# A change to a kernel

A Trainium2 kernel in raw Bass. Each change is traced through the code before it is run; then its result is given, and at the end why.

## The inputs

From the reference program:

~~~python
kernel_name = 'mk_perceiver_d1_seqx_r8_4521a3'
~~~

The reference program's inputs, by name, type and shape:

~~~text
x: float32 [1, 128, 512]
ctx_4096: float32 [1, 2048, 512]
L0_xattn_Wq: float32 [512, 4096]
L0_xattn_Wk: float32 [512, 1024]
L0_xattn_Wv: float32 [512, 1024]
L0_xattn_Wo: float32 [4096, 512]
L0_xattn_q_norm_w: float32 [128]
L0_xattn_k_norm_w: float32 [128]
L0_attn_in_proj_w: float32 [10304, 512]
L0_attn_conv_weight: float32 [6144, 4]
L0_attn_conv_bias: float32 [6144]
L0_attn_dt_bias: float32 [64]
L0_attn_A_log: float32 [64]
L0_attn_D: float32 [64]
L0_attn_norm_weight: float32 [4096]
L0_attn_out_proj_w: float32 [512, 4096]
L0_ffn_weight: float32 [512, 512]
L0_ffn_bias: float32 [512]
L0_ffn_lora_A: float32 [3, 16, 512]
L0_ffn_lora_B: float32 [3, 512, 16]
L0_ffn_lora_start_indices: int32 [4]
~~~

## The kernel

This version passes the check below. Parts that the changes do not touch are left out, as marked.

~~~python
from contextlib import ExitStack
import numpy as np
import concourse.bass as bass
from concourse import mybir
F32 = mybir.dt.float32
F32R = mybir.dt.float32r
I32 = mybir.dt.int32
ALU = mybir.AluOpType
ACT = mybir.ActivationFunctionType
AX = mybir.AxisListType
P = 128
Q = 128
CTX = 2048
KV = CTX + Q
DM = 512
DC = DM // P
HD = 128
HEADS, GROUPS = 32, 8
HPG = HEADS // GROUPS
TILES = KV // P
CHUNK = 512
CHUNKS = CTX // CHUNK
PARTS = CHUNKS + 1
SCORE_BANKS = 7
KT_BATCH = 4
KT_BATCHES = -(-TILES // KT_BATCH)
KN_SLOTS = 2 * KT_BATCH
RMS_EPS = 1e-6
MH, MP, MN, MG = 64, 64, 128, 8
MI = MH * MP
GW = MI // MG
GH = MH // MG
CONV = MI + 2 * MG * MN
TAPS = 4
XBC_TILES = CONV // P
X_TILES = MI // P
BLK = 512
BC_BLKS = 2 * MG * MN // BLK
TPB = BLK // P
LN_EPS = 1e-5
ADAPTERS, RANK = 3, 16
AR = ADAPTERS * RANK
def perceiver_program(nc, x, ctx_t, wq, wkv, wo, q_norm, k_norm, w_xbc, w_gate, w_dt, conv_w, conv_b,
                      dt_bias, a_log, d_skip, norm_w, w_out, ffn_w, ffn_b, lora_a, lora_b, starts, picks, out):
    st = ExitStack()
    with st:
        def sem(name):
            return st.enter_context(nc.semaphore(name))
        def sb(name, shape, dt=F32):
            return st.enter_context(nc.sbuf_tensor(name, shape, dt))
# ... lines 51 to 66 left out
        bank = [st.enter_context(nc.psum_tensor(f"bank{n}", [P, 512], F32)) for n in range(8)]
        at = ExitStack()
        def asb(name, shape, dt=F32):
            return at.enter_context(nc.sbuf_tensor(name, shape, dt))
# ... lines 71 to 119 left out
        after = sb("after", [P, P], F32R)
# ... lines 121 to 189 left out
        kn_ok = sem("kn_ok")
        v_hi_ok = sem("v_hi_ok")
        v_lo_ok = sem("v_lo_ok")
        k_tp = sem("k_tp")
        kt_hi_ok = sem("kt_hi_ok")
        kt_lo_ok = sem("kt_lo_ok")
        p_tp = sem("p_tp")
        pt_hi_ok = sem("pt_hi_ok")
# ... lines 198 to 204 left out
        pool_step = sem("pool_step")
        act_step = sem("act_step")
        w_in_in = [sem(f"w_in_in{n}") for n in range(8)]
        small2_in = sem("small2_in")
        norm_in = sem("norm_in")
        ffn_in = sem("ffn_in")
        xnt_ok = sem("xnt_ok")
        xnt_hi_ok = sem("xnt_hi_ok")
        xnt_lo_ok = sem("xnt_lo_ok")
        wg_hi_ok = sem("wg_hi_ok")
        wg_lo_ok = sem("wg_lo_ok")
        dt_done = sem("dt_done")
        blk_done = sem("blk_done")
        tap0_ok = sem("tap0_ok")
        taps_ok = sem("taps_ok")
        conv_ok = sem("conv_ok")
        x_tp = sem("x_tp")
        xs_ok = sem("xs_ok")
        gate_ok = sem("gate_ok")
        gatew_ok = sem("gatew_ok")
        sp_act = sem("sp_act")
        sp_dve = sem("sp_dve")
        dt_ok = sem("dt_ok")
        cb_done = sem("cb_done")
        gm_ok = sem("gm_ok")
        seg_ok = sem("seg_ok")
        seg_lo_ok = sem("seg_lo_ok")
        a_split = sem("a_split")
        seg_done = sem("seg_done")
        dec_ok = sem("dec_ok")
        mix_ok = sem("mix_ok")
        dtx_ok = sem("dtx_ok")
        xd_ok = sem("xd_ok")
        y_done = sem("y_done")
        y_ok = sem("y_ok")
        g_ms_ok = sem("g_ms_ok")
        g_rs_ok = sem("g_rs_ok")
        yn_ok = sem("yn_ok")
        y_tp = sem("y_tp")
        yt_ok = sem("yt_ok")
        op_done = sem("op_done")
        res_final = sem("res_final")
        la_done = sem("la_done")
        lt_ok = sem("lt_ok")
        ffn_done = sem("ffn_done")
        fin_ok = sem("fin_ok")
        out_done = sem("out_done")
        LOOPED = GROUPS - 2
        SMALL_LOADS, FFN_LOADS = 6, 6
        BIG = [("bc", n) for n in range(BC_BLKS)]
        for t in range(MG + 3):
            BIG += [("x", t), ("gate", t)] if t < MG else []
            BIG += [("out", t - 3)] if t >= 3 else []
        N_SC = HPG * CHUNKS
        N_EX = HPG * PARTS
        HALF = CHUNK // 2
        HALVES = CTX // HALF
        block = st.enter_context(nc.Block())
        q_bank, out_bank, key_bank = bank[2], bank[6], bank[7]
        def exp_bank(more, j):
            return bank[j % 2] if more else bank[2 + j % 4]
        def pt(more, j):
            if more or j % 4 < 2:
                return pt_hi[j % 2][:, :], pt_lo[j % 2][:, :]
            return wq_hi[:, j % 2, :], wq_lo[:, j % 2, :]
        FIRST_KV_BANKS = (1, 3, 4, 5, 6)
        def kv_bank(p, j):
            return bank[FIRST_KV_BANKS[j % 5]] if isinstance(p, int) and p == 0 else bank[3 + j % 3]
        def wo_bank(h):
            return bank[5 + h % 2]
        SCORE_ORDER = [1, 2, 0] + list(range(3, HPG * CHUNKS))
        EARLY = 5
        def exps_before(n):
            return n // CHUNKS * PARTS + n % CHUNKS + 1
        def big_buffer(kind, k):
            return w_in[BIG.index((kind, k)) % 8]
        def conv_tile(c, t):
            return X_TILES + TPB * c + t if c < BC_BLKS else TPB * (c - BC_BLKS) + t
        def conv_bank(c):
            return bank[(2, 3, 6, 0)[c]] if c < BC_BLKS else bank[2]
        def blocks_to(kind, k):
            at = BIG.index((kind, k))
            return sum(name != "out" for name, _ in BIG[:at + 1])
        def batch_tiles(b):
            return range(KT_BATCH * b, min(KT_BATCH * b + KT_BATCH, TILES))
        FILL = (14, 16, 10)
        @block.sync
        def _(sp):
            sp.dma_start(wkv_raw[:, :, :], wkv[0]).then_inc(wkv_in, 16)
            for n in range(HALVES):
                sp.dma_start(probs[:, :, n * HALF:(n + 1) * HALF], ctx_t[:, :, n * HALF:(n + 1) * HALF])\
                    .then_inc(ctx_in[n], 16)
                if n == 1:
                    sp.dma_start(res[:, :], x).then_inc(x_in, 16)
                if n == 3:
                    sp.dma_start(wx_raw[:, :, :], wq[0]).then_inc(wx_in, 16)
                    sp.dma_start(qkw[:, 0:1], q_norm).then_inc(small_in, 16)
                    sp.dma_start(qkw[:, 1:2], k_norm).then_inc(small_in, 16)
            for dst, src in ((wdt[:, :, :], w_dt), (cw[:, :, :], conv_w), (cb[:, :], conv_b),
                             (dtb[:, :], dt_bias.broadcast_to([P, MH])), (alog[:, :], a_log.broadcast_to([P, MH])),
                             (dskip[:, :], d_skip.broadcast_to([P, MH]))):
                sp.dma_start(dst, src).then_inc(small2_in, 16)
            sp.wait_ge(wq_ok, 1)
            sp.dma_start(wx_raw[:, :, :], wq[1]).then_inc(wx_in, 16)
            def load(dst, src, g, done):
                src = src[g] if isinstance(g, int) else src[bass.ds(g, 1)].rearrange("g p c n -> p (g c) n")
                sp.dma_start(dst[:, :, :], src).then_inc(done, 16)
            def group(i, more, more_q):
                if more:
                    sp.wait_ge(wkv_ok, i + 1)
                    load(wkv_raw, wkv, i + 1, wkv_in)
                    sp.wait_ge(wq_ok, i + 2)
                else:
                    sp.wait_ge(wo_ok, i)
                load(wx_raw, wo, i, wx_in)
                if more_q:
                    sp.wait_ge(wo_ok, i + 1)
                    load(wx_raw, wq, i + 2, wx_in)
            with sp.Fori(0, LOOPED) as i:
                group(i, True, True)
            group(LOOPED, True, False)
            group(LOOPED + 1, False, False)
            sp.wait_ge(kv_done, TILES * GROUPS)
            sources = {"bc": lambda k: w_xbc[MG + k], "x": lambda k: w_xbc[k], "gate": lambda k: w_gate[k],
                       "out": lambda k: w_out[k]}
            def load_big(m):
                kind, k = BIG[m]
                if m >= 8:
                    kind_before, k_before = BIG[m - 8]
                    if kind_before == "out":
                        sp.wait_ge(op_done, k_before + 1)
                    elif kind_before == "gate":
                        sp.wait_ge(wg_lo_ok, DC * (k_before + 1))
                    else:
                        sp.wait_ge(blk_done, blocks_to(kind_before, k_before))
                sp.dma_start(w_in[m % 8][:, :, :], sources[kind](k)).then_inc(w_in_in[m % 8], 16)
# ... lines 341 to 354 left out
        def _(pool):
            steps = [0]
            def link(ins):
                steps[0] += 1
                ins.then_inc(pool_step, 1)
                pool.wait_ge(pool_step, steps[0])
# ... lines 361 to 368 left out
            def layernorm_root(n):
                pool.wait_ge(ln_var, n)
                nc.gpsimd.tensor_tensor(rstd[:, :], mv[:, 1:2], neghalf[:, 0:1], ALU.pow).then_inc(ln_rs, 1)
            def flat(t):
                return t[:, :, :].rearrange("p c n -> p (c n)")
            def split_wkv(p):
                pool.wait_ge(wkv_in, p * 16 + 16)
                pool.wait_ge(kv_done, p * TILES)
                r, h, l = flat(wkv_raw), flat(wkv_hi), flat(wkv_lo)
                nc.gpsimd.tensor_tensor(h, r, zero1[:, 0:1].broadcast_to([P, DC * 2 * HD]), ALU.add).then_inc(wkv_hi_ok, 1)
                pool.wait_ge(wkv_hi_ok, p + 1)
                nc.gpsimd.tensor_tensor(l, r, h, ALU.subtract).then_inc(wkv_ok, 1)
            def lo_quarter(hi_ok, count, k, hi, lo, done):
                pool.wait_ge(hi_ok, count + (k + 1))
                part = nc.gpsimd.tensor_tensor(lo[:, k, :], wx_raw[:, k, :], hi[:, k, :], ALU.subtract)
                if k == 3:
                    part.then_inc(done, 1)
            def key_root(p, j):
                pool.wait_ge(k_ms_ok, p * TILES + (j + 1))
                nc.gpsimd.tensor_tensor(k_rs[:, j:j + 1], k_ms[:, j:j + 1], rms_eps[:, 0:1], ALU.add).then_inc(k_rs_ok, 1)
                pool.wait_ge(k_rs_ok, p * (2 * TILES) + (2 * j + 1))
                nc.gpsimd.tensor_tensor(k_rs[:, j:j + 1], k_rs[:, j:j + 1], neghalf[:, 0:1], ALU.pow).then_inc(k_rs_ok, 1)
            def query_root(p):
                pool.wait_ge(q_ms_ok, p + 1)
                nc.gpsimd.tensor_tensor(q_rs[:, :], q_ms[:, :], inv_hd[:, :], ALU.mult).then_inc(q_rs_ok, 1)
                pool.wait_ge(q_rs_ok, p * 3 + 1)
                nc.gpsimd.tensor_tensor(q_rs[:, :], q_rs[:, :], rms_eps[:, :], ALU.add).then_inc(q_rs_ok, 1)
                pool.wait_ge(q_rs_ok, p * 3 + 2)
                nc.gpsimd.tensor_tensor(q_rs[:, :], q_rs[:, :], neghalf[:, 0:HPG], ALU.pow).then_inc(q_rs_ok, 1)
# ... lines 398 to 406 left out
            def group(i, more, more_q):
                if more:
                    split_wkv(i + 1)
                for j in range(TILES):
                    if more:
                        key_root(i + 1, j)
                        if j == 2:
                            query_root(i + 1)
                    if 3 <= j < 7:
                        lo_quarter(wo_hi_ok, i * 4, j - 3, wo_hi, wo_lo, wo_ok)
                    if 13 <= j and more_q:
                        lo_quarter(wq_hi_ok, i * 4 + 8, j - 13, wq_hi, wq_lo, wq_ok)
            with pool.Fori(0, LOOPED) as i:
# ... lines 420 to 431 left out
            def segments_lo(g):
                if g >= 2:
                    pool.wait_ge(seg_done, 2 * (g - 1))
                nc.gpsimd.tensor_tensor(seg_lo[g % 2][:, :, :],
                                        a_lo[:, g * GH:(g + 1) * GH].unsqueeze(2).broadcast_to([P, GH, P]),
                                        upto[:, :].unsqueeze(1).broadcast_to([P, GH, P]), ALU.mult).then_inc(seg_lo_ok, 1)
            def group_inputs(g):
                x3 = xs[:, g * GW:(g + 1) * GW].rearrange("p (h d) -> p h d", h=GH)
                pool.wait_ge(xs_ok, g + 1)
                if g >= 2:
                    pool.wait_ge(y_done, g - 1)
                    pool.wait_ge(y_ok, g - 1)
                nc.gpsimd.tensor_tensor(dtx[g % 2][:, :].rearrange("p (h d) -> p h d", h=GH), x3,
                                        dt[:, g * GH:(g + 1) * GH].unsqueeze(2).broadcast_to([P, GH, MP]),
                                        ALU.mult).then_inc(dtx_ok, 1)
                nc.gpsimd.tensor_tensor(xd[g % 2][:, :].rearrange("p (h d) -> p h d", h=GH), x3,
                                        dskip[:, g * GH:(g + 1) * GH].unsqueeze(2).broadcast_to([P, GH, MP]),
                                        ALU.mult).then_inc(xd_ok, 1)
            def group_root(g):
                r = slice(g, g + 1)
                pool.wait_ge(g_ms_ok, g + 1)
                link(nc.gpsimd.tensor_scalar(g_rs[:, r], g_ms[:, r], 1.0 / GW, LN_EPS, ALU.mult, ALU.add))
                nc.gpsimd.tensor_tensor(g_rs[:, r], g_rs[:, r], neghalf[:, 0:1], ALU.pow).then_inc(g_rs_ok, 1)
            def gate_lo(g, chunks):
                w = big_buffer("gate", g)
                for k in chunks:
                    pool.wait_ge(wg_hi_ok, DC * g + k + 1)
                    nc.gpsimd.tensor_tensor(wg_lo[:, k, :], w[:, k, :], wg_hi[:, k, :], ALU.subtract).then_inc(wg_lo_ok, 1)
            gate_lo(0, range(DC))
            for t in range(MG + 2):
                if 1 <= t <= MG:
                    group_inputs(t - 1)
                if t < MG:
                    segments_lo(t)
                if t + 1 < MG:
                    gate_lo(t + 1, range(2))
                if t >= 2:
                    group_root(t - 2)
                if t + 1 < MG:
                    gate_lo(t + 1, range(2, DC))
            layernorm_root(3)
        @block.scalar
        def _(act):
            def hi_part(dst, src, done):
                nc.scalar.activation(dst, src, ACT.Copy).then_inc(done, 1)
            def key_squares(p, j):
                act.wait_ge(kv_done, p * TILES + (j + 1))
                if not (isinstance(p, int) and j == 0):
                    act.wait_ge(k_ms_ok, p * TILES + j)
                nc.scalar.activation(junk[:, :], kv_bank(p, j)[:, 0:HD], ACT.Square, scale=HD ** -0.5,
                                     accum_out=k_ms[:, j:j + 1]).then_inc(k_ms_ok, 1)
            def values_hi(p, j):
                hi_part(v_hi[:, j, :], kv_bank(p, j)[:, HD:2 * HD], v_hi_ok)
            def keys_hi(p, b):
                t = batch_tiles(b)
                act.wait_ge(k_tp, p * KT_BATCHES + (b + 1))
                hi_part(kt_hi[:, t.start * P:t.stop * P], key_bank[:, 0:len(t) * P], kt_hi_ok)
            def queries_raw(p):
                act.wait_ge(q_done, p + 1)
                nc.scalar.activation(q_raw[:, :, :].rearrange("p h d -> p (h d)"), q_bank[:, :], ACT.Copy)\
                    .then_inc(q_raw_ok, 1)
            def queries_hi(p):
                act.wait_ge(qt_ok, p + 1)
                hi_part(qt_hi[:, :], q_tmp[:, :, :].rearrange("p h d -> p (h d)"), qt_hi_ok)
            def exps_hi(i, j, more):
                act.wait_ge(p_tp, i * TILES + (j + 1))
                slots = 2 if more else 4
                if j >= slots:
                    act.wait_ge(pv_done, i * TILES + (j - slots + 1))
                hi_part(pt(more, j)[0], exp_bank(more, j)[:, :], pt_hi_ok)
            def hi_quarter(k, hi, done):
                hi_part(hi[:, k, :], wx_raw[:, k, :], done)
            def context_hi(n):
                act.wait_ge(ctx_in[n], 16)
                hi_part(kv_hi[:, :, n * HALF:(n + 1) * HALF], probs[:, :, n * HALF:(n + 1) * HALF], ctx_hi_ok)
            act.wait_ge(wkv_in, 16)
            hi_part(wkv_hi[:, :, :], wkv_raw[:, :, :], wkv_hi_ok)
            context_hi(0)
            context_hi(1)
            for j in range(TILES):
                if j == 12:
                    queries_raw(0)
                key_squares(0, j)
                values_hi(0, j)
                if j % 2 == 0 and j // 2 + 2 < HALVES:
                    context_hi(j // 2 + 2)
                if j == 3:
                    act.wait_ge(ln_tp, 1)
                    hi_part(kv_hi[:, :, CTX:KV], bank[0][:, :].rearrange("p (c n) -> p c n", c=DC), xt_hi_ok)
                if j >= 6 and (j - 6) % KT_BATCH == 0:
                    keys_hi(0, (j - 6) // KT_BATCH)
                if j == 16:
                    queries_hi(0)
                if j in (3, 5, 7, 8):
                    if j == 3:
                        act.wait_ge(wx_in, 16)
                    hi_quarter((3, 5, 7, 8).index(j), wq_hi, wq_hi_ok)
            keys_hi(0, 3)
            keys_hi(0, 4)
            act.wait_ge(wx_in, 32)
            for k in range(4):
                hi_quarter(k, wq_hi, wq_hi_ok)
            def group(i, more, more_q):
                for h in range(HPG):
                    act.wait_ge(max_ok, i * HPG + (h + 1))
                    for c in range(PARTS):
                        if c < CHUNKS:
                            src, dst = bank[(CHUNKS * h + c) % SCORE_BANKS][:, :], probs[:, h, c * CHUNK:(c + 1) * CHUNK]
                        else:
                            src, dst = key_bank[:, h * P:(h + 1) * P], probs[:, h, CTX:KV]
                        nc.scalar.activation(dst, src, ACT.Exp, bias=neg_max[:, h:h + 1],
                                             accum_out=part_sum[:, h, c:c + 1]).then_inc(exp_ok, 1)
                if more:
                    queries_raw(i + 1)
                exps_hi(i, 0, more)
                if more:
                    key_squares(i + 1, 0)
                for j in range(TILES):
                    if j + 1 < TILES:
                        exps_hi(i, j + 1, more)
                        if more:
                            key_squares(i + 1, j + 1)
                    if more or j + 1 == TILES:
                        act.wait_ge(pv_done, i * TILES + (j + 1))
                    if j + 1 == TILES:
                        hi_part(o_hi[:, :], out_bank[:, :], o_hi_ok)
                    if more:
                        if j >= 1:
                            act.wait_ge(kn_ok, i * TILES + (TILES + j + 1))
                        if j + 1 == TILES:
                            keys_hi(i + 1, 4)
                        values_hi(i + 1, j)
                        if j == 7:
                            queries_hi(i + 1)
                        if j in (5, 9, 13, 15):
                            keys_hi(i + 1, 3 if j == 15 else (j - 5) // KT_BATCH)
                    if 1 <= j <= 4:
                        if j == 1:
                            act.wait_ge(wx_in, i * 32 + (48 if more else 32))
                            act.wait_ge(wo_done, i * HPG + 1)
                        hi_quarter(j - 1, wo_hi, wo_hi_ok)
                    if more_q and 11 <= j <= 14:
                        if j == 11:
                            act.wait_ge(wx_in, i * 32 + 64)
                            act.wait_ge(q_done, i + 2)
                        hi_quarter(j - 11, wq_hi, wq_hi_ok)
            with act.Fori(0, LOOPED) as i:
                group(i, True, True)
            group(LOOPED, True, False)
            group(LOOPED + 1, False, False)
            act.wait_ge(small2_in, 16 * SMALL_LOADS)
            act.wait_ge(res_ok, HPG * GROUPS + 1)
            nc.scalar.activation(neg_a[:, :], alog[:, :], ACT.Exp).then_inc(sp_act, 1)
            act.wait_ge(ln_tp, 2)
            nc.scalar.activation(xnt[:, :, :].rearrange("p c n -> p (c n)"), bank[0][:, :], ACT.Copy).then_inc(xnt_ok, 1)
            hi_part(xnt_hi[:, :, :].rearrange("p c n -> p (c n)"), bank[0][:, :], xnt_hi_ok)
            act.wait_ge(sp_dve, 2)
            nc.scalar.activation(sp_t[:, 2, :], sp_t[:, 1, :], ACT.Exp).then_inc(sp_act, 1)
            act.wait_ge(sp_dve, 3)
            nc.scalar.activation(sp_t[:, 4, :], sp_t[:, 3, :], ACT.Ln).then_inc(sp_act, 1)
            def last_tap(c):
                act.wait_ge(blk_done, blocks_to("bc", c) if c < BC_BLKS else blocks_to("x", c - BC_BLKS))
                if c >= 2:
                    act.wait_ge(conv_ok, c - 1)
                for t in range(TPB):
                    k = conv_tile(c, t)
                    last = nc.scalar.activation(cacc[c % 2][:, t, :], conv_bank(c)[:, t * P:(t + 1) * P], ACT.Identity,
                                                scale=cw[:, k, TAPS - 1:TAPS], bias=cb[:, k:k + 1])
                last.then_inc(tap0_ok, 1)
            def conv_silu(c):
                act.wait_ge(taps_ok, c + 1)
                if c < BC_BLKS:
                    dst = bc_t[:, TPB * c:TPB * (c + 1), :]
                else:
                    g = c - BC_BLKS
                    if g >= 2:
                        act.wait_ge(x_tp, g - 1)
                    dst = xc_t[g % 2][:, :, :]
                nc.scalar.activation(dst, cacc[c % 2][:, :, :], ACT.Silu).then_inc(conv_ok, 1)
            def gate_hi(g):
                m = BIG.index(("gate", g))
                act.wait_ge(w_in_in[m % 8], 16 * (m // 8 + 1))
                if g >= 1:
                    act.wait_ge(blk_done, blocks_to("gate", g - 1))
                for k in range(DC):
                    hi_part(wg_hi[:, k, :], w_in[m % 8][:, k, :], wg_hi_ok)
            def gate_silu(g):
                act.wait_ge(blk_done, blocks_to("gate", g))
                if g >= 2:
                    act.wait_ge(gatew_ok, g - 1)
                nc.scalar.activation(sg[g % 2][:, :], bank[3][:, :], ACT.Silu).then_inc(gate_ok, 1)
# ... lines 623 to 627 left out
            for t in range(MG + 3):
# ... lines 629 to 632 left out
                if 1 <= t <= MG:
                    g = t - 1
                    for half in range(2):
                        act.wait_ge(seg_done, 2 * g + half + 1)
                        if g >= 2 and half == 0:
                            act.wait_ge(y_done, g - 1)
                        nc.scalar.activation(dec[g % 2][:, 4 * half:4 * half + 4, :].rearrange("p h n -> p (h n)"),
# ... lines 640 to 666 left out
        def _(dve):
            steps = [0]
            def link(ins):
                steps[0] += 1
                ins.then_inc(dve_step, 1)
                dve.wait_ge(dve_step, steps[0])
            def lo_part(dst, src, hi, done):
                nc.vector.tensor_tensor(dst, src, hi, ALU.subtract).then_inc(done, 1)
            def layernorm(n):
                link(nc.vector.bn_stats(stats[:, :], res[:, :]))
                link(nc.vector.bn_aggr(mv[:, :], stats[:, :]))
                nc.vector.tensor_scalar(mv[:, 1:2], mv[:, 1:2], LN_EPS, None, ALU.add).then_inc(ln_var, 1)
                dve.wait_ge(ln_rs, n)
                nc.vector.tensor_scalar(xn[:, :], res[:, :], mv[:, 0:1], rstd[:, 0:1], ALU.subtract, ALU.mult)\
                    .then_inc(ln_out, 1)
            def keys_normed(p, j):
                dve.wait_ge(k_rs_ok, p * (2 * TILES) + (2 * j + 2))
                if j >= KN_SLOTS:
                    dve.wait_ge(k_tp, p * KT_BATCHES + (j // KT_BATCH - 1))
                nc.vector.tensor_scalar(kn[:, j % KN_SLOTS, :], kv_bank(p, j)[:, 0:HD], k_rs[:, j:j + 1], None, ALU.mult)\
                    .then_inc(kn_ok, 1)
            def values_lo(p, j):
                dve.wait_ge(v_hi_ok, p * TILES + (j + 1))
                lo_part(v_lo[:, j, :], kv_bank(p, j)[:, HD:2 * HD], v_hi[:, j, :], v_lo_ok)
            def keys_lo(p, b):
                t = batch_tiles(b)
                s = slice(t.start * P, t.stop * P)
                dve.wait_ge(kt_hi_ok, p * KT_BATCHES + (b + 1))
                lo_part(kt_lo[:, s], key_bank[:, 0:len(t) * P], kt_hi[:, s], kt_lo_ok)
            def queries_squares(p):
                dve.wait_ge(q_raw_ok, p + 1)
                nc.vector.tensor_tensor(q_tmp[:, :, :], q_raw[:, :, :], q_raw[:, :, :], ALU.mult).then_inc(q_sq_ok, 1)
                dve.wait_ge(q_sq_ok, p + 1)
                nc.vector.tensor_reduce(q_ms[:, :], q_tmp[:, :, :], AX.X, ALU.add).then_inc(q_ms_ok, 1)
            def queries_normed(p):
                dve.wait_ge(q_rs_ok, p * 3 + 3)
                nc.vector.tensor_tensor(q_tmp[:, :, :], q_raw[:, :, :], q_rs[:, :].unsqueeze(2).broadcast_to([P, HPG, HD]),
                                        ALU.mult).then_inc(qn_ok, 1)
            def queries_weighted(p):
                dve.wait_ge(q_tp, p + 1)
                nc.vector.tensor_scalar(q_tmp[:, :, :].rearrange("p h d -> p (h d)"), q_bank[:, :], qkw[:, 2:3], None,
                                        ALU.mult).then_inc(qt_ok, 1)
            def queries_lo(p):
                dve.wait_ge(qt_hi_ok, p + 1)
                lo_part(qt_lo[:, :], q_tmp[:, :, :].rearrange("p h d -> p (h d)"), qt_hi[:, :], qt_lo_ok)
            def exps_lo(i, j, more):
                hi, lo = pt(more, j)
                dve.wait_ge(pt_hi_ok, i * TILES + (j + 1))
                lo_part(lo, exp_bank(more, j)[:, :], hi, pt_lo_ok)
            dve.sem_inc(res_ok, 1)
            link(nc.vector.memset(res_odd[:, :], 0.0))
            def context_lo(n):
                s = slice(n * HALF, (n + 1) * HALF)
                dve.wait_ge(ctx_hi_ok, n + 1)
                lo_part(kv_lo[:, :, s], probs[:, :, s], kv_hi[:, :, s], ctx_lo_ok)
            dve.wait_ge(wkv_hi_ok, 1)
            lo_part(wkv_lo[:, :, :], wkv_raw[:, :, :], wkv_hi[:, :, :], wkv_ok)
            context_lo(0)
            context_lo(1)
            dve.wait_ge(x_in, 16)
            dve.wait_ge(const_ok, 5)
            layernorm(1)
            for j in range(TILES):
                if j == 12:
                    queries_squares(0)
                values_lo(0, j)
                if j >= 1:
                    keys_normed(0, j - 1)
                if j % 2 == 0 and j // 2 + 2 < HALVES:
                    context_lo(j // 2 + 2)
                if j == 3:
                    dve.wait_ge(xt_hi_ok, 1)
                    lo_part(kv_lo[:, :, CTX:KV], bank[0][:, :].rearrange("p (c n) -> p c n", c=DC), kv_hi[:, :, CTX:KV],
                            xt_lo_ok)
                if j == 7:
                    dve.wait_ge(small_in, 32)
                    link(nc.vector.tensor_scalar(qkw[:, 2:3], qkw[:, 0:1], qkw[:, 1:2], float(HD) ** -0.5,
                                                 ALU.mult, ALU.mult))
                if j >= 6 and (j - 6) % KT_BATCH == 0:
                    keys_lo(0, (j - 6) // KT_BATCH)
                if j == 13:
                    queries_normed(0)
                if j == 16:
                    queries_weighted(0)
                if j == 16:
                    queries_lo(0)
            keys_normed(0, TILES - 1)
            keys_lo(0, 3)
            def chunk_maximum(i, n):
                dve.wait_ge(scores, i * N_SC + (SCORE_ORDER.index(n) + 1))
                nc.vector.tensor_reduce(part_max[:, n // CHUNKS, n % CHUNKS:n % CHUNKS + 1], bank[n % SCORE_BANKS][:, :],
                                        AX.X, ALU.max).then_inc(part_max_ok, 1)
            def latents_maxima(i):
                dve.wait_ge(last_scores, i + 1)
                nc.vector.tensor_reduce(part_max[:, :, CHUNKS], key_bank[:, :].rearrange("p (h n) -> p h n", h=HPG),
                                        AX.X, ALU.max).then_inc(part_max_ok, 1)
            def head_maximum(i, h):
                dve.wait_ge(part_max_ok, i * (N_SC + 1) + (CHUNKS * (h + 1) + 1))
                nc.vector.tensor_reduce(neg_max[:, h:h + 1], part_max[:, h, :], AX.X, ALU.max, negate=True)\
                    .then_inc(max_ok, 1)
            chunk_maximum(0, SCORE_ORDER[0])
            keys_lo(0, 4)
            for n in SCORE_ORDER[1:CHUNKS]:
                chunk_maximum(0, n)
            latents_maxima(0)
            head_maximum(0, 0)
            chunk_maximum(0, EARLY - 1)
            def group(i, more):
                for h in range(1, HPG):
                    for n in range(max(CHUNKS * h, EARLY), CHUNKS * (h + 1)):
                        chunk_maximum(i, n)
                    head_maximum(i, h)
                exps_lo(i, 0, more)
                for j in range(TILES):
                    if j + 1 < TILES:
                        exps_lo(i, j + 1, more)
                    if j == 2:
                        dve.wait_ge(exp_ok, i * N_EX + N_EX)
                        nc.vector.tensor_reduce(row_sum[:, :], part_sum[:, :, :], AX.X, ALU.add).then_inc(sum_ok, 1)
                        dve.wait_ge(sum_ok, i + 1)
                        nc.vector.reciprocal(inv_sum[:, :], row_sum[:, :]).then_inc(inv_ok, 1)
                    if j + 1 == TILES:
                        if more:
                            keys_normed(i + 1, j)
                            for n in SCORE_ORDER[:2]:
                                chunk_maximum(i + 1, n)
                            keys_lo(i + 1, 4)
                        dve.wait_ge(o_hi_ok, i + 1)
                        lo_part(o_lo[:, :], out_bank[:, :], o_hi[:, :], o_lo_ok)
                    if more:
                        values_lo(i + 1, j)
                        if j == 0:
                            keys_normed(i + 1, 0)
                        if j + 1 < TILES - 1:
                            keys_normed(i + 1, j + 1)
                        if j == 1:
                            queries_squares(i + 1)
                        if j == 3:
                            queries_normed(i + 1)
                        if j == 6:
                            queries_weighted(i + 1)
                        if j == 8:
                            queries_lo(i + 1)
                        if j in (5, 9, 13, 15):
                            keys_lo(i + 1, 3 if j == 15 else (j - 5) // KT_BATCH)
                if more:
                    chunk_maximum(i + 1, SCORE_ORDER[2])
                    chunk_maximum(i + 1, SCORE_ORDER[3])
                    latents_maxima(i + 1)
                    head_maximum(i + 1, 0)
                for h in range(HPG):
                    if h == 2 and more:
                        chunk_maximum(i + 1, EARLY - 1)
                    to = (res, res_odd)[h % 2]
                    dve.wait_ge(wo_done, i * HPG + (h + 2))
                    dve.wait_ge(res_ok, i * HPG + h)
                    if h == 0:
                        dve.wait_ge(inv_ok, i + 1)
                    nc.vector.scalar_tensor_tensor(out=to[:, :], in0=wo_bank(h)[:, :], scalar=inv_sum[:, h:h + 1],
                                                   in1=to[:, :], op0=ALU.mult, op1=ALU.add).then_inc(res_ok, 1)
            with dve.Fori(0, LOOPED) as i:
                group(i, True)
            group(LOOPED, True)
            group(LOOPED + 1, False)
            dve.wait_ge(res_ok, HPG * GROUPS + 1)
            link(nc.vector.tensor_tensor(res[:, :], res[:, :], res_odd[:, :], ALU.add))
            layernorm(2)
            dve.wait_ge(small2_in, 16 * SMALL_LOADS)
            dve.wait_ge(dt_done, 1)
            X, NA, E, U, L, T = (sp_t[:, k, :] for k in range(6))
            nc.vector.tensor_tensor(X, bank[1][:, 0:MH], dtb[:, :], ALU.add).then_inc(sp_dve, 1)
            dve.wait_ge(sp_dve, 1)
            nc.vector.scalar_tensor_tensor(out=NA, in0=X, scalar=-1.0, in1=X, op0=ALU.mult, op1=ALU.min).then_inc(sp_dve, 1)
            dve.wait_ge(sp_act, 2)
            nc.vector.tensor_scalar(U, E, 1.0, None, ALU.add).then_inc(sp_dve, 1)
            dve.wait_ge(sp_dve, 3)
            link(nc.vector.tensor_scalar(T, U, -1.0, None, ALU.add))
            link(nc.vector.tensor_scalar(NA, T, 0.0, None, ALU.is_equal))
            link(nc.vector.tensor_tensor(T, T, NA, ALU.add))
            link(nc.vector.reciprocal(T, T))
            link(nc.vector.tensor_tensor(T, T, E, ALU.mult))
            dve.wait_ge(sp_act, 3)
            link(nc.vector.tensor_tensor(T, T, L, ALU.mult))
            link(nc.vector.tensor_tensor(NA, NA, E, ALU.mult))
            link(nc.vector.tensor_tensor(T, T, NA, ALU.add))
            nc.vector.scalar_tensor_tensor(out=dt[:, :], in0=X, scalar=zero1[:, 0:1], in1=T, op0=ALU.max, op1=ALU.add)\
                .then_inc(dt_ok, 1)
            dve.wait_ge(dt_ok, 1)
            nc.vector.scalar_tensor_tensor(out=a_dt[:, :], in0=dt[:, :], scalar=-1.0, in1=neg_a[:, :],
                                           op0=ALU.mult, op1=ALU.mult).then_inc(dt_ok, 1)
            dve.wait_ge(dt_ok, 2)
            nc.vector.tensor_copy(a_hi[:, :], a_dt[:, :]).then_inc(a_split, 1)
            dve.wait_ge(a_split, 1)
            lo_part(a_lo[:, :], a_dt[:, :], a_hi[:, :], a_split)
            def other_taps(c):
                dve.wait_ge(tap0_ok, c + 1)
                for back in range(1, TAPS):
                    for t in range(TPB):
                        k = conv_tile(c, t)
                        last = nc.vector.scalar_tensor_tensor(
                            out=cacc[c % 2][:, t, back:Q], in0=conv_bank(c)[:, t * P:(t + 1) * P - back],
                            scalar=cw[:, k, TAPS - 1 - back:TAPS - back], in1=cacc[c % 2][:, t, back:Q],
                            op0=ALU.mult, op1=ALU.add)
                    if back + 1 < TAPS:
                        link(last)
                last.then_inc(taps_ok, 1)
            def segments_hi(g):
                if g >= 2:
                    dve.wait_ge(seg_done, 2 * (g - 1))
                nc.vector.tensor_tensor(seg_hi[g % 2][:, :, :],
                                        a_hi[:, g * GH:(g + 1) * GH].unsqueeze(2).broadcast_to([P, GH, P]),
                                        upto[:, :].unsqueeze(1).broadcast_to([P, GH, P]), ALU.mult).then_inc(seg_ok, 1)
            dve.wait_ge(xnt_hi_ok, 1)
            flat = "p c n -> p (c n)"
            lo_part(xnt_lo[:, :, :].rearrange(flat), bank[0][:, :], xnt_hi[:, :, :].rearrange(flat), xnt_lo_ok)
            for c in range(BC_BLKS):
                other_taps(c)
            dve.wait_ge(const_ok, 7)
            for t in range(MG + 2):
                if t < MG:
                    other_taps(BC_BLKS + t)
                    segments_hi(t)
                if t == 0:
                    for half in range(2):
                        dve.wait_ge(cb_done, half + 1)
                        nc.vector.tensor_tensor(gm[:, 4 * half:4 * half + 4, :],
# ... lines 893 to 931 left out
            dve.wait_ge(la_done, 1)
            nc.vector.tensor_scalar(lt[:, :], bank[1][0:AR, 0:Q], lmask[:, 0:1], None, ALU.mult).then_inc(lt_ok, 1)
            dve.wait_ge(ffn_done, 1)
            nc.vector.tensor_tensor(fin[:, :], bank[2][:, :], res[:, :], ALU.add).then_inc(fin_ok, 1)
        @block.tensor
        def _(pe):
            def split_product(dst, a_hi, a_lo, b_hi, b_lo, start, stop):
                nc.tensor.matmul(dst, a_hi, b_hi, start=start, stop=False)
                nc.tensor.matmul(dst, a_hi, b_lo, start=False, stop=False)
                return nc.tensor.matmul(dst, a_lo, b_hi, start=False, stop=stop)
            def keep_clock(n):
                for _ in range(n):
                    nc.tensor.matmul(bank[7][:, 0:P], ident[:, :], ident[:, :], start=True, stop=True)
            def rows_transposed(n):
                pe.wait_ge(ln_out, n)
                for c in range(DC):
                    last = nc.tensor.transpose(bank[0][:, c * P:(c + 1) * P], xn[:, c * P:(c + 1) * P], ident[:, :])
                last.then_inc(ln_tp, 1)
            def queries():
                for c in range(DC):
                    last = split_product(q_bank[:, :], kv_hi[:, c, CTX:KV], kv_lo[:, c, CTX:KV], wq_hi[:, c, :], wq_lo[:, c, :],
                                         c == 0, c == DC - 1)
                last.then_inc(q_done, 1)
            def queries_transposed(p):
                pe.wait_ge(qn_ok, p + 1)
                for h in range(HPG):
                    last = nc.tensor.transpose(q_bank[:, h * P:(h + 1) * P], q_tmp[:, h, :], ident[:, :])
                last.then_inc(q_tp, 1)
            def keys_values(p, j):
                banks = 5 if isinstance(p, int) and p == 0 else 3
                if j >= banks:
                    pe.wait_ge(v_lo_ok, p * TILES + (j - banks + 1))
                    pe.wait_ge(kn_ok, p * TILES + (j - banks + 1))
                t = slice(j * P, (j + 1) * P)
                for c in range(DC):
                    last = split_product(kv_bank(p, j)[:, 0:2 * HD], kv_hi[:, c, t], kv_lo[:, c, t], wkv_hi[:, c, :], wkv_lo[:, c, :],
                                         c == 0, c == DC - 1)
                last.then_inc(kv_done, 1)
            def keys_transposed(p, b):
                t = batch_tiles(b)
                pe.wait_ge(kn_ok, p * TILES + t.stop)
                if b >= 1:
                    pe.wait_ge(kt_lo_ok, p * KT_BATCHES + b)
                for k, j in enumerate(t):
                    last = nc.tensor.transpose(key_bank[:, k * P:(k + 1) * P], kn[:, j % KN_SLOTS, :], ident[:, :])
                last.then_inc(k_tp, 1)
            pe.sem_inc(wo_done, 1)
            pe.wait_ge(const_ok, 5)
            keep_clock(FILL[0])
            for j in range(TILES):
                if j == 0:
                    pe.wait_ge(wkv_ok, 1)
                if j == 3:
                    rows_transposed(1)
                if j < CTX // P and j % 2 == 0:
                    pe.wait_ge(ctx_lo_ok, j // 2 + 1)
                if j == 12:
                    pe.wait_ge(wq_ok, 1)
                    pe.wait_ge(xt_lo_ok, 1)
                    queries()
                if j == 15:
                    queries_transposed(0)
                keys_values(0, j)
                if j >= 6 and (j - 6) % KT_BATCH == 0:
                    keys_transposed(0, (j - 6) // KT_BATCH)
            keys_transposed(0, 3)
            def chunk_scores(i, n):
                h, c = n // CHUNKS, n % CHUNKS
                s, k = slice(h * P, (h + 1) * P), slice(c * CHUNK, (c + 1) * CHUNK)
                split_product(bank[n % SCORE_BANKS][:, :], qt_hi[:, s], qt_lo[:, s], kt_hi[:, k], kt_lo[:, k], True, True)\
                    .then_inc(scores, 1)
            def latents_scores(p):
                pe.wait_ge(kt_lo_ok, p * KT_BATCHES + KT_BATCHES)
                for h in range(HPG):
                    s = slice(h * P, (h + 1) * P)
                    last = split_product(key_bank[:, s], qt_hi[:, s], qt_lo[:, s], kt_hi[:, CTX:KV], kt_lo[:, CTX:KV], True, True)
                last.then_inc(last_scores, 1)
            pe.wait_ge(qt_lo_ok, 1)
            pe.wait_ge(kt_lo_ok, 3)
            chunk_scores(0, SCORE_ORDER[0])
            keys_transposed(0, 4)
            pe.wait_ge(v_lo_ok, TILES)
            for n in SCORE_ORDER[1:CHUNKS]:
                chunk_scores(0, n)
            latents_scores(0)
            chunk_scores(0, EARLY - 1)
            def group(i, more):
                def exps_transposed(j):
                    if j == 0:
                        pe.wait_ge(exp_ok, i * N_EX + exps_before(14 if more else 12))
                    elif j == 1:
                        if more:
                            pe.wait_ge(exp_ok, i * N_EX + exps_before(15))
                    elif j == (2 if more else 4):
                        pe.wait_ge(exp_ok, i * N_EX + N_EX)
                    slots = 2 if more else 4
                    if j >= slots:
                        pe.wait_ge(pt_lo_ok, i * TILES + (j - slots + 1))
                    for h in range(HPG):
                        last = nc.tensor.transpose(exp_bank(more, j)[:, h * P:(h + 1) * P],
                                                   probs[:, h, j * P:(j + 1) * P], ident[:, :])
                    last.then_inc(p_tp, 1)
                for n in range(EARLY, N_SC):
                    if n == 5:
                        pe.wait_ge(res_ok, i * HPG)
                    elif n == 6:
                        pe.wait_ge(res_ok, i * HPG + 1)
                    elif n >= SCORE_BANKS:
                        pe.wait_ge(exp_ok, i * N_EX + exps_before(n - SCORE_BANKS))
                    chunk_scores(i, n)
                if more:
                    pe.wait_ge(wq_ok, i + 2)
                    pe.wait_ge(exp_ok, i * N_EX + exps_before(9))
                    queries()
                    pe.wait_ge(wkv_ok, i + 2)
                    pe.wait_ge(exp_ok, i * N_EX + exps_before(10))
                    keys_values(i + 1, 0)
                    pe.wait_ge(exp_ok, i * N_EX + exps_before(11))
                    keys_values(i + 1, 1)
                exps_transposed(0)
                exps_transposed(1)
                if more:
                    keys_values(i + 1, 2)
                else:
                    exps_transposed(2)
                ahead = 1 if more else 3
                for j in range(TILES):
                    if (j >= 1 or not more) and j + ahead < TILES:
                        exps_transposed(j + ahead)
                    if more and j in (5, 9, 13):
                        keys_transposed(i + 1, (j - 5) // KT_BATCH)
                    if more and j == 5:
                        queries_transposed(i + 1)
                    if more and j == TILES - 1:
                        keys_transposed(i + 1, 3)
                        pe.wait_ge(qt_lo_ok, i + 2)
                        for n in SCORE_ORDER[:2]:
                            chunk_scores(i + 1, n)
                    pe.wait_ge(pt_lo_ok, i * TILES + (j + 1))
                    split_product(out_bank[:, :], v_hi[:, j, :], v_lo[:, j, :], *pt(more, j),
                                  j == 0, j == TILES - 1).then_inc(pv_done, 1)
                    if more and 1 <= j < TILES - 2:
                        keys_values(i + 1, j + 2)
                if more:
                    chunk_scores(i + 1, SCORE_ORDER[2])
                    keys_transposed(i + 1, 4)
                    pe.wait_ge(v_lo_ok, i * TILES + (2 * TILES - 1))
                    pe.wait_ge(kn_ok, i * TILES + (2 * TILES - 1))
                    chunk_scores(i + 1, SCORE_ORDER[3])
# ... lines 1081 to 1083 left out
                for h in range(HPG):
                    s = slice(h * P, (h + 1) * P)
                    if h == 2 and more:
                        pe.wait_ge(v_lo_ok, i * TILES + 2 * TILES)
                        chunk_scores(i + 1, EARLY - 1)
                    if h >= 2:
                        pe.wait_ge(res_ok, i * HPG + h)
# ... lines 1091 to 1096 left out
            def product(dst, lhs, rhs):
                for c in range(DC):
                    last = nc.tensor.matmul(dst, lhs(c), rhs(c), start=c == 0, stop=c == DC - 1)
                return last
# ... lines 1101 to 1105 left out
            def big(kind, k):
                m = BIG.index((kind, k))
                pe.wait_ge(w_in_in[m % 8], 16 * (m // 8 + 1))
                return w_in[m % 8]
            def conv_block(c):
                w = big("bc", c) if c < BC_BLKS else big("x", c - BC_BLKS)
                if c == BC_BLKS - 1:
                    pe.wait_ge(xnt_lo_ok, 1)
                if c >= BC_BLKS:
                    pe.wait_ge(taps_ok, 1 if c == BC_BLKS else c)
                for t in range(TPB):
                    s = slice(t * P, (t + 1) * P)
                    last = product(conv_bank(c)[:, s], lambda k: w[:, k, s], lambda k: xnt[:, k, :])
                last.then_inc(blk_done, 1)
            for c in range(BC_BLKS):
                conv_block(c)
            for t in range(MG + 3):
# ... lines 1123 to 1184 left out
                if t >= 3:
# ... lines 1186 to 1188 left out
                    for k in range(TPB):
                        last = nc.tensor.matmul(bank[7][:, :], yt[g % 2][:, k, :], w[:, k, :],
                                                start=g == 0 and k == 0, stop=g == MG - 1 and k == TPB - 1)
                    last.then_inc(op_done, 1)
            pe.wait_ge(res_final, 1)
# ... lines 1194 to 1202 left out
def kernel(**inputs):
    from concourse import bacc
    from concourse.bass_utils import run_bass_kernel_spmd
    def a(name):
        return np.asarray(inputs[name])
    def chunks(m):
        return np.ascontiguousarray(m.reshape(-1, P, m.shape[1]).transpose(1, 0, 2))
    def column_blocks(m, width):
        return np.ascontiguousarray(m.reshape(m.shape[0] // P, P, -1, width).transpose(2, 1, 0, 3))
# ... lines 1212 to 1240 left out
    for name, v in arrays.items():
        given[f"in_{name}"] = np.ascontiguousarray(v)
        args.append(nc.dram_tensor(f"in_{name}", v.shape, mybir.dt.from_np(v.dtype), kind="ExternalInput").ap())
    args.append(nc.dram_tensor("layer_out", (Q, DM), F32, kind="ExternalOutput").ap())
# ... lines 1245 to 1248 left out
~~~

## The check

Each version is built for the chip and then run in the instruction-level simulator with its race detector on. The run must end, and the outputs must be finite and agree with the reference within bounds. A version can fail by a data race, a semaphore race, a deadlock, NaN or inf, wrong values, a read of memory that it has not written, or a refusal by the build. The simulator fills memory that was never written with NaN and refuses most reads of bytes that still belong to an earlier tile. The race detector takes semaphore waits and drains, with what follows from them, as order. Queue order serves between TensorE's matmuls and transposes, except in the row-tile case below; on another engine it does not order a compute instruction's write after an earlier compute instruction's read, whatever the distance. It also counts as data races, when nothing orders them, two engines on one PSUM bank and 32-partition quadrant, reads included; two matmuls from different row tiles of one tiling mode into one bank and quadrant; and two Pool instructions in which different Q7 cores both read or both write the same 16 partitions, the cores being counted from each operand's start partition. A wait on an engine's compute instruction covers its earlier compute instructions. Most reads of SBUF or PSUM bytes last written under another tensor's name are refused, padding included.

## Change 1, to the kernel above

~~~diff
--- before.py
+++ after.py
@@ -511,6 +511,8 @@
             for j in range(TILES):
                 if j == 12:
                     queries_raw(0)
+                if j == 15:
+                    queries_hi(0)
                 key_squares(0, j)
                 values_hi(0, j)
                 if j % 2 == 0 and j // 2 + 2 < HALVES:
@@ -520,8 +522,6 @@
                     hi_part(kv_hi[:, :, CTX:KV], bank[0][:, :].rearrange("p (c n) -> p c n", c=DC), xt_hi_ok)
                 if j >= 6 and (j - 6) % KT_BATCH == 0:
                     keys_hi(0, (j - 6) // KT_BATCH)
-                if j == 16:
-                    queries_hi(0)
                 if j in (3, 5, 7, 8):
                     if j == 3:
                         act.wait_ge(wx_in, 16)
@@ -729,6 +729,10 @@
             for j in range(TILES):
                 if j == 12:
                     queries_squares(0)
+                if j == 15:
+                    queries_weighted(0)
+                if j == 16:
+                    queries_lo(0)
                 values_lo(0, j)
                 if j >= 1:
                     keys_normed(0, j - 1)
@@ -746,10 +750,6 @@
                     keys_lo(0, (j - 6) // KT_BATCH)
                 if j == 13:
                     queries_normed(0)
-                if j == 16:
-                    queries_weighted(0)
-                if j == 16:
-                    queries_lo(0)
             keys_normed(0, TILES - 1)
             keys_lo(0, 3)
             def chunk_maximum(i, n):
@@ -815,8 +815,6 @@
                     latents_maxima(i + 1)
                     head_maximum(i + 1, 0)
                 for h in range(HPG):
-                    if h == 2 and more:
-                        chunk_maximum(i + 1, EARLY - 1)
                     to = (res, res_odd)[h % 2]
                     dve.wait_ge(wo_done, i * HPG + (h + 2))
                     dve.wait_ge(res_ok, i * HPG + h)
@@ -824,6 +822,8 @@
                         dve.wait_ge(inv_ok, i + 1)
                     nc.vector.scalar_tensor_tensor(out=to[:, :], in0=wo_bank(h)[:, :], scalar=inv_sum[:, h:h + 1],
                                                    in1=to[:, :], op0=ALU.mult, op1=ALU.add).then_inc(res_ok, 1)
+                if more:
+                    chunk_maximum(i + 1, EARLY - 1)
             with dve.Fori(0, LOOPED) as i:
                 group(i, True)
             group(LOOPED, True)
@@ -994,7 +994,6 @@
                 keys_values(0, j)
                 if j >= 6 and (j - 6) % KT_BATCH == 0:
                     keys_transposed(0, (j - 6) // KT_BATCH)
-            keys_transposed(0, 3)
             def chunk_scores(i, n):
                 h, c = n // CHUNKS, n % CHUNKS
                 s, k = slice(h * P, (h + 1) * P), slice(c * CHUNK, (c + 1) * CHUNK)
@@ -1007,8 +1006,9 @@
                     last = split_product(key_bank[:, s], qt_hi[:, s], qt_lo[:, s], kt_hi[:, CTX:KV], kt_lo[:, CTX:KV], True, True)
                 last.then_inc(last_scores, 1)
             pe.wait_ge(qt_lo_ok, 1)
-            pe.wait_ge(kt_lo_ok, 3)
+            pe.wait_ge(kt_lo_ok, 2)
             chunk_scores(0, SCORE_ORDER[0])
+            keys_transposed(0, 3)
             keys_transposed(0, 4)
             pe.wait_ge(v_lo_ok, TILES)
             for n in SCORE_ORDER[1:CHUNKS]:
~~~

### Trace

1. Hunks in order.
 - ACT prologue: `queries_hi(0)` goes from the end of j=16 to the head of j=15 (q_tmp, qt_hi, `qt_ok`, `qt_hi_ok`).
 - DVE prologue: `queries_weighted(0)` goes to the head of j=15 and `queries_lo(0)` to the head of j=16, out of the tail of j=16 (bank 2, q_tmp, qt_lo, `q_tp`, `qt_lo_ok`).
 - DVE group: `chunk_maximum(i + 1, EARLY - 1)` goes from h==2 to after the h loop (bank 4, part_max, `part_max_ok`).
 - PE: `keys_transposed(0, 3)` goes from before to after the first `chunk_scores`, and the wait on `kt_lo_ok` drops from 3 to 2 (bank 7, bank 1, kn).

2. ACT move. Can `act.wait_ge(qt_ok, p + 1)` at j=15 close a cycle? `qt_ok` comes from DVE at the head of j=15, which waits `q_tp` 1. PE issues `queries_transposed(0)` at its j=15 before `keys_values(0, 15)`, after `qn_ok` 1, which DVE gives at j=13. Before that PE passes `keys_transposed(0, 2)` at j=14: `kn_ok` 12 (DVE j=12) and `kt_lo_ok` 2 (DVE j=10). DVE j=14 does `keys_lo(0, 2)`, needing `kt_hi_ok` 3 from ACT j=14, needing `k_tp` 3 from PE j=14. Nothing there needs ACT's tile 15. The Pool's prologue, which calls `query_root(0)`, is left out, but its printed body needs only `q_ms_ok`, raised at DVE j=12. No cycle appears in the printed lines.

3. DVE move. q_tmp is overwritten by `queries_weighted` after PE's transposes read it, ordered by `dve.wait_ge(q_tp, p + 1)`. ACT reads it after `qt_ok`, and `queries_lo` follows `qt_hi_ok`. At j=15 DVE then waits `v_hi_ok` 16, which ACT raises after its `queries_hi(0)`; that needs only the `qt_ok` already given. The data of the queries is in order.

4. What does `qt_lo_ok` 1 now cover? Old tail of j=16: `values_lo(0, 16)`, `keys_normed(0, 15)`, then `queries_lo(0)`. New order of DVE from j=15: weighted, values_lo 15, keys_normed 14, then at j=16 `queries_lo(0)`, values_lo 16, keys_normed 15. So `keys_normed(0, 15)` now follows the increment of `qt_lo_ok` instead of preceding it.

5. Which bank does tile 15 hold? `FIRST_KV_BANKS[j % 5]` with j=15 gives index 0, bank 1. Tile 16 is in bank 3. `keys_normed(0, 15)` reads `kv_bank(p, j)[:, 0:HD]`, bank 1 columns 0 to 127 on all 128 partitions.

6. First score chunk. `SCORE_ORDER[0]` is 1, so h=0, c=1, keys 512 to 1023, tiles 4 to 7, batch 1. Is `kt_lo_ok` 2 enough for the operands? Batches 0 and 1 are done at 2, and each `keys_lo` follows its `keys_hi`, so kt_hi and kt_lo are ready. The destination is `bank[n % SCORE_BANKS]`, bank 1, all 512 columns.

7. Does any wait put DVE's read of tile 15 before that matmul? PE's waits by then: `keys_values(0, 16)` has `v_lo_ok` 12 and `kn_ok` 12; `keys_transposed(0, 2)` has `kn_ok` 12; then `qt_lo_ok` 1 and `kt_lo_ok` 2. `keys_normed(0, 15)` is the sixteenth `kn_ok` increment. Formerly `keys_transposed(0, 3)` stood first with `pe.wait_ge(kn_ok, p * TILES + t.stop)`, t.stop 16, and `qt_lo_ok` came after that read too. Both covers are gone. `kt_lo_ok` 2 is met at DVE j=10. The other readers of bank 1 for tile 15 are covered: ACT's square and value copy lead to `v_hi_ok` 16, and `values_lo(0, 15)` precedes `queries_lo(0)` on DVE.

8. So TensorE's write of bank 1 and VectorE's read of bank 1 have no order. The Trainium skill's page on PSUM says that two engines on one bank and quadrant at once collide without arbitration. The write may also overwrite tile 15's keys before they are normed. The schedule makes it likely: DVE must still wait for `v_hi_ok` 17, which needs `kv_done` 17, while PE goes from tile 16 directly to the score.

9. Remaining PE order. `keys_transposed(0, 3)` now follows the score: `kn_ok` 16 and `kt_lo_ok` 3 are met by DVE's loop; `k_tp` 4 lets ACT do `keys_hi(0, 3)`, DVE `keys_lo(0, 3)`, then `keys_transposed(0, 4)` with `kt_lo_ok` 4. DVE takes `chunk_maximum(0, 1)` after that, with `scores` 1 already issued. No deadlock.

10. Group hunk. Chunk 4 sits in bank 4; the wo banks are 5 and 6, so the h=2 and h=3 residual adds do not depend on its maximum. `scores` needed is 5, the order of `part_max_ok` counts is kept (five before, chunk 4 sixth), and `head_maximum(i, 1)` still waits for 9. The reuse of bank 4 by chunk 11 waits on the exponentials, after the maxima. This one holds.

11. Weighing: the unordered pair on bank 1, `keys_normed(0, 15)` against `chunk_scores(0, 1)`, is met once, in the prologue, and no printed wait orders it on any schedule. Wrong keys would be a later consequence. A data race is forecast.

Verdict before the run: it fails with a data race (chance of passing: 3 in 100).

### Result

The version failed with a data race.

~~~text
PsumBankConflict: PSUM bank conflict (core 0): PE WRITE(bank1) and the earlier DVE READ(bank1) both use PSUM bank 1, partitions 0-31, and nothing orders them: the earlier instruction is DVE instruction #57 and engine PE is only synchronized with DVE instructions through #55.
Prior Instruction I-1860 : DVE TensorScalarPtr wait:S[k_tp]>=2 out=[dt.float32@kn_set+896:[[1024, 128], [1, 128]]] in=[dt.float32@bank1_set:[[512, 128], [1, 128]], dt.float32@k_rs_set+15:[[17, 128], [1, 1]]] op0=AluOpType.mult reverse0=False op1=AluOpType.bypass reverse1=False apply_transpose=False is_tensor_scalar_addr=False is_scalar_tensor_tensor=False is_tensor_tensor_scan=False negate_second_output=False  update:S[kn_ok]++1
Current Instruction I-3211 :  PE Matmult wait:S[kt_lo_ok]>=2 out=[dt.float32@bank1_set:[[512, 128], [1, 512]]] in=[dt.float32r@kt_hi_set+512:[[2176, 128], [1, 512]], dt.float32r@qt_hi_set:[[512, 128], [1, 128]]] start_tensor_calc=True stop_tensor_calc=False tile_size=(128, 128) tile_position=(0, 0) 
~~~

## Trying a fix

Step 7 found this: DVE #57, reading `k_rs_set+15` and writing `kn_set+896` (slot 7), is `keys_normed(0, 15)`; PE is synchronized through #55, likely `queries_lo(0)`. `chunk_scores(0, 1)` writes bank 1 uncovered. PE needs `kn_ok` 16 first, without restoring the transpose order.

~~~diff
--- before.py
+++ after.py
@@ -1008,4 +1008,5 @@
             pe.wait_ge(qt_lo_ok, 1)
             pe.wait_ge(kt_lo_ok, 2)
+            pe.wait_ge(kn_ok, TILES - 1)
             chunk_scores(0, SCORE_ORDER[0])
             keys_transposed(0, 3)
~~~

The sixteenth `kn_ok` increment is tile 15's key norm, so the wait orders the bank 1 read before the score. The kernel before the change required that count at this place through `keys_transposed(0, 3)`, and DVE reaches it needing only `k_tp` 2, so no cycle is expected. Tile 16 in bank 3 stays covered by `keys_transposed(0, 4)`. The remaining risk is a second fault in the moved chunk 4 maximum or in left-out lines, which seems small. Chance of passing: 94 in 100.

The patched version passed the check.

The patch cures the race in the simulator (not run on a chip). It adds only the missing count: the first score still comes before `keys_transposed(0, 3)`, and the overlap taken away with tile 15's norm in bank 1 was the fault. "needing only `k_tp` 2" is false: DVE also needs `k_rs_ok` 32, `v_hi_ok` 17 and, through `keys_lo(0, 2)`, `k_tp` 3. By the printed lines, `queries_lo(0)` after `keys_normed(0, 15)` would serve too, undoing that move (not run). The moved chunk 4 maximum was not tested alone.

## Why change 1 failed

The deciding rule, that two engines on one PSUM bank and quadrant need an order, stands in the check and on the Trainium skill's PSUM page. Before the change the `kn_ok` wait of `keys_transposed(0, 3)` protected these lines, and so did `queries_lo(0)` after the read. By that page an overlap on a chip raises an error and colliding reads are mostly wrong; a late read would also take scores for keys (not run).

The trace in hindsight. Steps 4 to 8 decided it and hold: the order of the increments, the bank that the tile and the chunk share, and the loss of both covers. Step 2 touched the Pool prologue, which is left out, and said so. The patched version keeps the moves of steps 2, 3, 9 and 10, and its run showed no deadlock or race with them together; none was run alone. Whether wrong keys would have come out was not run.

To carry over. When an increment that another engine uses as cover is moved earlier in its queue, or a wait of that engine is moved later, list the instructions that are no longer covered. Check the PSUM banks and quadrants that each of them reads or writes, and its SBUF bytes, against what the other engine touches before some other wait covers them.
